# A change to a kernel

A Trainium2 kernel in raw Bass. Each change is traced through the code before it is run; then its result is given, and at the end why.

## The inputs

The reference program's inputs, by name, type and shape:

~~~text
x: float32 [3125, 128]
src: int32 [100000]
dst: int32 [100000]
edge_attr_32: float32 [100000, 32]
edge_type_8: int32 [100000]
edge_weight: float32 [100000]
L0_gnn_weight: float32 [128, 128]
L0_gnn_bias: float32 [128]
L0_gnn_bn_gamma: float32 [128]
L0_gnn_bn_beta: float32 [128]
L1_gnn_weight: float32 [8, 128, 128]
L2_gnn_att: float32 [8, 32]
L3_gnn_Wq: float32 [128, 128]
L3_gnn_bq: float32 [128]
L3_gnn_Wk: float32 [128, 128]
L3_gnn_bk: float32 [128]
L3_gnn_Wv: float32 [128, 128]
L3_gnn_bv: float32 [128]
L3_gnn_We: float32 [32, 8]
L3_gnn_be: float32 [8]
L3_gnn_Wo: float32 [128, 128]
L3_gnn_bo: float32 [128]
~~~

## The kernel

This version passes the check below. Parts that the changes do not touch are left out, as marked.

~~~python
import concourse.bass as bass
from concourse import mybir
from contextlib import ExitStack
F32 = mybir.dt.float32
BF16 = mybir.dt.bfloat16
I32 = mybir.dt.int32
ALU = mybir.AluOpType
ACT = mybir.ActivationFunctionType
AXX = mybir.AxisListType.X
ENG = mybir.EngineType
P = 128
N = 3125
F = 128
E = 100000
EF = 32
NREL = 8
HEADS = 8
HD = F // HEADS
NB = -(-N // P)
NBX = NB + 1
NLAST = N - (NB - 1) * P
NLAST16 = 48
EP = 125
EP16 = 112
EC = E // EP
REC = 16
D_, S_, T_, W_, POS_, EE_ = 0, 1, 2, 3, 4, 8
NKEY = 64
PADKEY = NKEY * NKEY - 1
BODY = 16
QUAD = 4
HALF = 8
T = -(-(E // P + 1 + NB) // BODY) * BODY
BODIES = T // BODY
FL = P + 1
CE = BODIES * FL
BIG = 1e30
LN_EPS = 1e-5
ATT = 16
ATT_BUFS = 5
ATT_STEPS = 2 * ATT_BUFS
ATT_ROUNDS = EC // ATT // ATT_STEPS
GROUPS = P * EC // P
MG_T = E // P
TC = -(-T // P)
MSG = F + 1
PLACES = P * T
NQ = T // QUAD
NH = T // HALF
T_FULL = -(-(E // P + 1 + NB - 1) // HALF) * HALF
NQ_FULL = T_FULL // QUAD
NH_FULL = T_FULL // HALF
RING = 6
SPAN = RING * HALF
QUADS = SPAN // QUAD
DEEP = 4
HOTS = 8
TURNED = 5
TURN_AHEAD = 3
ENDS = 6
AHEAD = 3
ROUNDS = T // SPAN
CHUNKS = SPAN // BODY
SETS = -(-BODIES // QUAD)
N_BASES = BODIES * (QUAD + 1)
REL_BUFS = 7
SET_AT = 4
END_AT = SET_AT + 4 * SETS + 4
N_FIRST = 1 + QUAD
N_CONSTS = 5 + 7 + 1 + 2 * HEADS
assert EP * EC == E and EC % (2 * ATT * ATT_BUFS) == 0 and NB % 2 == 1 and T * REC * 4 <= 56 * 1024
assert SPAN * 2 * F + QUAD * F + 2 * QUAD * HEADS <= T * REC and SPAN * (F + 1) + AHEAD * HALF + (TURNED + HOTS) * QUAD * F <= T * REC and ROUNDS * SPAN == T and RING % 2 == RING % AHEAD == 0
assert BODY * HEADS == P and CHUNKS == 3
def gnn(nc, a, out):
    ctx = ExitStack()
    with ctx:
        def sb(name, shape, dt=F32):
            return ctx.enter_context(nc.sbuf_tensor(name, shape, dt))
        def sem(name):
            return ctx.enter_context(nc.semaphore(name))
        def dram(name, shape, dt=F32):
            return nc.dram_tensor(name, shape, dt, kind="Internal").ap()
# ... lines 83 to 89 left out
        work = sb("work", [P, T * REC])
        scores = sb("scores", [P, T * HEADS])
        flags = sb("flags", [P, CE + 1], BF16)
        X = sb("X", [P, NB, F])
# ... lines 94 to 148 left out
        banks = ctx.enter_context(nc.psum_tensor("banks", [P, 8, QUAD * P], F32))
# ... lines 150 to 152 left out
        block_sums = banks[:, 0:7, :].rearrange("p b (q c) -> p (b q) c", c=P)
        N_OH = AHEAD * HALF * P
        onehot = arena[:, 0:N_OH].rearrange("p (a b c) -> p a b c", a=AHEAD, c=P)
        fields = arena[:, N_OH:N_OH + 5 * T].rearrange("p (a t) -> p a t", a=5)
        onehot_t = onehot[:, 2, :, :].rearrange("p (a b) c -> p a b c", b=QUAD)
        flat_acc_0 = acc[:, :, :].rearrange("p b f -> p (b f)")
        recs = work[:, 0:EC * REC].rearrange("p (c w) -> p c w", w=REC)
        H = work[:, 0:NB * F].rearrange("p (b f) -> p b f", f=F)
        H2 = work[:, NB * F:2 * NB * F].rearrange("p (b f) -> p b f", f=F)
        sc_t = scores[:, :].rearrange("p (t h) -> p t h", h=HEADS)
        msg_ring = work[:, 0:SPAN * MSG].rearrange("p (s w) -> p s w", w=MSG)
        msg_seq = work[:, 0:SPAN * MSG].rearrange("p (i s f) -> p i s f", i=RING, f=MSG)
        group_rows = [work[:, c * P * REC:(c + 1) * P * REC] for c in range(TC - 1)] + [
            attr[:, :, :, :].rearrange("p a b c -> p (a b c)")[:, 0:P * REC]]
        src_lo = flags[:, 0:2 * T].bitcast(F32)
        src_f = fields[:, 1, :]
        weight = fields[:, 3, :]
        src_local = work[:, SPAN * MSG:SPAN * MSG + AHEAD * HALF]
        oht0 = SPAN * MSG + AHEAD * HALF
        onehot_tq = work[:, oht0:oht0 + TURNED * QUAD * P].rearrange("p (r q c) -> p r q c", q=QUAD, c=P)
        ohq0 = oht0 + TURNED * QUAD * P
        onehot_q = work[:, ohq0:ohq0 + HOTS * QUAD * P].rearrange("p (r q c) -> p r q c", q=QUAD, c=P)
        quad_bank = [psA[:, 2 * i:2 * i + 2, :].rearrange("p a (b c) -> p (a b) c", c=P) for i in range(4)]
        ps_turn = [psT[:, 0, :, :], psT[:, 1, :, :], quad_bank[0], quad_bank[1]]
        ps_got = [psG[:, 0, :, :], psG[:, 1, :, :], quad_bank[2], quad_bank[3]]
        row_ring = work[:, 0:SPAN * F].rearrange("p (s w) -> p s w", w=F)
        gat_ring = work[:, 0:SPAN * (F + HEADS)].rearrange("p (s w) -> p s w", w=F + HEADS)
        kv_ring = work[:, 0:SPAN * 2 * F].rearrange("p (s w) -> p s w", w=2 * F)
        prod = work[:, SPAN * 2 * F:SPAN * 2 * F + QUAD * F]
        raw0 = SPAN * 2 * F + QUAD * F
        raws = work[:, raw0:raw0 + 2 * QUAD * HEADS].rearrange("p (a w) -> p a w", a=2)
        span_oh = arena[:, 0:SPAN * P].rearrange("p (q j c) -> p q j c", j=QUAD, c=P)
        spare = SPAN * P
        seg_a = arena[:, spare:spare + P]
        seg_b = arena[:, spare + P:spare + 2 * P]
        turned = arena[0:HEADS, spare + 2 * P:spare + 3 * P]
        sc_ring = arena[:, spare + 3 * P:spare + 6 * P].rearrange("p (c w) -> p c w", c=CHUNKS)
        spare += 6 * P
        ends_sel = arena[:, spare:spare + 2 * BODY].rearrange("p (a t) -> p a t", a=2)
        ends_in = arena[0:HEADS, spare + 2 * BODY:spare + 4 * BODY].rearrange("p (a t) -> p a t", a=2)
        carry = arena[0:HEADS, spare + 4 * BODY:spare + 6 * BODY + 1]
        carry_col = arena[:, spare + 6 * BODY + 2:spare + 6 * BODY + 4]
        rescale = arena[0:HEADS, spare + 6 * BODY + 4:spare + 6 * BODY + 7]
        flat_attr = attr[:, :, :, :].rearrange("p a b c -> p (a b c)")
        oht_ring = flat_attr[:, 0:2 * QUAD * P].rearrange("p (r q c) -> p r q c", q=QUAD, c=P)
        carry_exp = flat_attr[0:HEADS, 2 * QUAD * P:2 * QUAD * P + 2 * P].rearrange("p (a k) -> p a k", a=2)
        links = [flat_attr[0:HEADS, 1280 + i * T // 2:1280 + (i + 1) * T // 2].bitcast(BF16) for i in range(3)]
        first_local = flat_attr[0:HEADS, 1280 + 3 * T // 2:1280 + 3 * T // 2 + BODIES]
        turn_bank = psA[:, 0:2, :].rearrange("p a b -> p (a b)")
        link_bank = psA[:, 2:4, :].rearrange("p a b -> p (a b)")
        quad_sums = psA[:, 4:8, 0:F + HEADS]
        quad_bases = maps[:, 0:N_BASES].rearrange("p (c v) -> p c v", v=QUAD + 1)
        scan_in = [onehot[:, 0, 4 * i:4 * i + 4, :] for i in range(2)]
        scan_id = [onehot[:, 1, 4 * i:4 * i + 4, :] for i in range(2)]
        ids_row = [onehot[0:HEADS, 2, :, :].rearrange("p a b -> p (a b)")[:, 0:T],
                   onehot[0:HEADS, 0, :, :].rearrange("p a b -> p (a b)")[:, 0:T]]
        same_row = [onehot[0:HEADS, 1, :, :].rearrange("p a b -> p (a b)")[:, 0:T],
                    flat_acc_0[0:HEADS, T:2 * T]]
        rel_oh = arena[:, N_OH:N_OH + REL_BUFS * QUAD * P].rearrange("p (q j c) -> p q j c", j=QUAD, c=P)
        spare_bank = banks[:, 7, :]
        stage0 = 2 * NB * F
        rel_stage = work[:, stage0:stage0 + 2 * NREL * F].rearrange("p (r w) -> p r w", r=2)
        kv_stage = rel_stage[:, :, 0:2 * F]
        dst_i = scores[:, 0:EC].bitcast(I32)
        src_i = scores[:, EC:2 * EC].bitcast(I32)
        typ_i = scores[:, 2 * EC:3 * EC].bitcast(I32)
        w_in = scores[:, 3 * EC:4 * EC]
        key = scores[:, 4 * EC:5 * EC]
        hit = scores[:, 5 * EC:6 * EC]
        cnt = scores[:, 6 * EC:7 * EC]
        key_i = scores[:, 7 * EC:8 * EC].bitcast(I32)
        zeros = onehot[:, :, :, :].rearrange("p a b c -> p (a b c)")[:, 0:EC]
        place = onehot[:, :, :, :].rearrange("p a b c -> p (a b c)")[:, EC:2 * EC]
        flat_acc = acc[:, :, :].rearrange("p b f -> p (b f)")
        hits = hit, key_i.bitcast(F32), flat_acc[:, 0:EC]
        ranks = [psA[:, 4 * i:4 * i + 4, :].rearrange("p a b -> p (a b)")[:, 0:EC] for i in range(2)]
        unused = [hits[0], hits[1], flat_acc[:, 0:EC], flat_acc[:, 3 * T:3 * T + EC]]
        base_ps = psA[:, 2:4, :].rearrange("p a (b c) -> p (a b) c", c=P)
        ident = ident_w[:, HEADS:HEADS + P]
        place_i = acc[:, :, :].rearrange("p b f -> p (b f)")[:, 0:EC].bitcast(I32)
        sort_rec = acc[:, :, :].rearrange("p b f -> p (b f)")[:, EC:EC + HALF * REC].rearrange(
            "p (c w) -> p c w", w=REC)
        dst_id = acc[:, :, :].rearrange("p b f -> p (b f)")[:, 0:T]
        map_tmp = onehot[:, :, :, :].rearrange("p a b c -> p (a b c)")[:, 0:T]
        map_tmp2 = onehot[:, :, :, :].rearrange("p a b c -> p (a b c)")[:, T:2 * T]
        map_rhs = acc[:, :, :].rearrange("p b f -> p (b f)")[:, T:2 * T]
        tile_no = acc[:, :, :].rearrange("p b f -> p (b f)")[:, 2 * T:3 * T]
        tile_no_i = tile_no.bitcast(I32)
        place_t = acc[:, :, :].rearrange("p b f -> p (b f)")[:, 3 * T:4 * T].bitcast(I32)
        place_t2 = idx_a[:, 0:T]
        def bc(ap, n):
            return ap.rearrange("p (k o) -> p k o", o=1).to_broadcast([ap.shape[0], ap.shape[1], n])
        def rep(ap, n):
            return ap.rearrange("p (o k) -> p o k", o=1).to_broadcast([ap.shape[0], n, ap.shape[1]])
        def blocks_of(engine, row, first, n, top=NB):
            _, regs = nc.values_load_multi_w_load_instructions(
                maps[row:row + 1, bass.ds(first, n)], engines=[engine], min_val=0, max_val=top,
                skip_runtime_bounds_check_because="the tile map points to blocks 0 to NB")
            return regs
# ... lines 252 to 259 left out
        work_zero = sem("work_zero")
        work_free = sem("work_free")
        iota_set = sem("iota_set")
        dve_consts = sem("dve_consts")
        attr_in = [sem(f"attr_in{i}") for i in range(ATT_BUFS)]
        attr_t = sem("attr_t")
        attr_t_sb = sem("attr_t_sb")
        attr_mm = sem("attr_mm")
        bias_put = sem("bias_put")
        counts_set = sem("counts_set")
        base_mm = sem("base_mm")
        recs_set = sem("recs_set")
        rec_out = sem("rec_out")
        flag_set = sem("flag_set")
        so_tot = sem("so_tot")
        so_base = sem("so_base")
        so_place = sem("so_place")
        so_copy = sem("so_copy")
        so_sent = sem("so_sent")
        so_pass = sem("so_pass")
        so_in = sem("so_in")
        map_col = sem("map_col")
        map_mm = sem("map_mm")
        map_set = sem("map_set")
        gap_set = sem("gap_set")
        gap_out = sem("gap_out")
        tail_out = sem("tail_out")
        group_in = [sem(f"group_in{i}") for i in range(TC)]
        group_t = sem("group_t")
        field_copy = [sem(f"field_copy{i}") for i in range(2)]
        tiles_set = sem("tiles_set")
        quad_out = [sem(f"quad_out{i}") for i in range(QUADS)]
        quad_in = [sem(f"quad_in{i}") for i in range(QUADS)]
        msg_in = [sem(f"msg_in{i}") for i in range(RING)]
        oh_rdy = sem("oh_rdy")
        tr_done = sem("tr_done")
        oht_rdy = sem("oht_rdy")
        got = sem("got")
        pool_turns = sem("pool_turns")
        quad_rdy = sem("quad_rdy")
        prod_rdy = sem("prod_rdy")
        sum_rdy = sem("sum_rdy")
        agg = sem("agg")
        added = sem("added")
        acc_used = sem("acc_used")
        links_set = sem("links_set")
        sums_done = sem("sums_done")
        wgt_rdy = sem("wgt_rdy")
        ex_rdy = sem("ex_rdy")
        ids_wide = sem("ids_wide")
        ids_turned = sem("ids_turned")
        ids_copied = sem("ids_copied")
        tile_ends = sem("tile_ends")
        ends_copied = sem("ends_copied")
        tile_ends_rdy = sem("tile_ends_rdy")
        sc_turned = sem("sc_turned")
        ends_rdy = sem("ends_rdy")
        ends_mm = sem("ends_mm")
        carry_rdy = sem("carry_rdy")
        carry_mm = sem("carry_mm")
        diff_rdy = sem("diff_rdy")
        diff_turned = sem("diff_turned")
        rescale_exp = sem("rescale_exp")
        rescale_rdy = sem("rescale_rdy")
        rescale_turned = sem("rescale_turned")
        scaled = sem("scaled")
        src_sub = sem("src_sub")
        apart_rdy = sem("apart_rdy")
        centred = sem("centred")
        squared = sem("squared")
        ln_var = sem("ln_var")
        ln_sd = sem("ln_sd")
        h_rdy = sem("h_rdy")
        h_t = sem("h_t")
        h_t_sb = sem("h_t_sb")
        h_mm = sem("h_mm")
        h_out = sem("h_out")
        h_out_act = sem("h_out_act")
        tab_out = [sem(f"tab_out{i}") for i in range(2)]
        msgs_done = sem("msgs_done")
        bn_in = sem("bn_in")
        bn_mm = sem("bn_mm")
        bn_var = sem("bn_var")
        bn_sd = sem("bn_sd")
        out_done = sem("out_done")
        block = ctx.enter_context(nc.Block())
        at_agg = {"0b": 0, "1": T_FULL, "2": 2 * T_FULL, "3": 3 * T_FULL}
        at_added = {"2": 2 * HALF, "3": T_FULL + 4 * HALF}
        at_quad = {"0a": 0, "2": NQ_FULL, "3": 2 * NQ_FULL}
        at_got = at_quad
        at_oh = {"0a": 0, "0b": NQ_FULL, "1": NQ_FULL + NH_FULL, "2": 2 * NQ_FULL + NH_FULL,
                 "3": 3 * NQ_FULL + NH_FULL}
        at_turn = at_quad
        at_oht = at_quad
        quad_turns = [len(range(k, NQ_FULL, QUADS)) for k in range(QUADS)]
        at_in = {"1": 0, "2": 1, "3": 2}
        at_chunk = {"2": 0, "3": BODIES}
        at_scaled = {"2": 0, "3": 2 * (BODIES - 1)}
        squares_at = {1: 0, "bn": 2, 2: 4, 3: 6, 4: 8}
        tab_at = {0: (0, 0), 1: (13, 12), 2: (14, 13), 3: (27, 25)}
        def attr_rounds(engine, start, stop, first, second, steps=range(ATT_STEPS)):
            def round_(g):
                for i in steps:
                    first(g, i)
                    if start or i:
                        second(g, i - 1)
            if stop - start == 1:
                round_(start)
            else:
                with engine.Fori(start, stop) as g:
                    round_(g)
        def nodes_part(i):
            return slice(0, NB // 2) if i == 0 else slice(NB // 2, NB)
        def wait_if(engine, semaphore, value):
            if not (isinstance(value, int) and value == 0):
                engine.wait_ge(semaphore, value)
        def steps(body):
            for i in range(BODIES + 2):
                for k in range(4):
                    body(i, k, 4 * i + k, 0 < i <= BODIES)
        def field_out(copy, engine, i):
            engine.wait_ge(group_t, i + 1)
            k = min(P, T - (i // 4) * P)
            ts = slice((i // 4) * P, (i // 4) * P + k)
            ps = psT[:, i % 2, :, 0:k]
# ... lines 385 to 392 left out
        def pout(b):
            return psA[:, 4 * (b % 2):4 * (b % 2) + 4, :].rearrange("p a b -> p (a b)")
        @block.sync
        def _(sp):
            def edge_rows(dst, name, done):
                for rows in (slice(0, EP16), slice(EP16, EP)):
                    sp.dma_start(dst[rows, :], a[name].rearrange("(p c) -> p c", c=EC)[rows, :]).then_inc(done, 16)
            sp.wait_ge(pads_set, 1)
            edge_rows(dst_i, "dst", edges_in)
# ... lines 402 to 429 left out
            def load_half(first, h):
                sp.dma_start(msg_seq[:, h, :, :].rearrange("p s w -> p (s w)"),
                             msgs_p[:, bass.ds(first * MSG, HALF * MSG)]).then_inc(msg_in[h], 16)
# ... lines 433 to 457 left out
        def _(pool):
# ... lines 459 to 511 left out
            for c in range(TC):
                k = min(P, T - c * P)
                nc.gpsimd.indirect_dma_start(
                    group_rows[c][0:k, :], None, rec.rearrange("(g e) w -> g (e w)", e=P),
# ... lines 516 to 520 left out
            pool.wait_ge(tail_out, 16)
            for q in range(NQ_FULL):
                pool.wait_ge(quad_rdy, q + 1)
                for t in range(QUAD * q, QUAD * (q + 1)):
# ... lines 525 to 531 left out
            for i in range(2):
                pool.wait_ge(tab_out[i], 16 * tab_at[1][i])
            for q in range(NQ_FULL):
                if q >= QUADS:
                    pool.wait_ge(agg, at_agg["1"] + QUAD * (q + 1) - SPAN)
# ... lines 537 to 540 left out
            for n, table, ring in ((2, gat_table, gat_ring), (3, kv_table, kv_ring)):
# ... lines 542 to 546 left out
                for i in range(2):
                    pool.wait_ge(tab_out[i], 16 * tab_at[n][i])
                for q in range(NQ_FULL):
                    if q >= QUADS:
                        pool.wait_ge(agg, at_agg[f"{n}"] + QUAD * (q + 1) - SPAN)
# ... lines 552 to 556 left out
        def _(act):
# ... lines 558 to 566 left out
            def load(dst, src):
                act.dma_start(dst, src).then_inc(consts_in, 16)
# ... lines 569 to 573 left out
                for i, n in enumerate(("L0_gnn_bias", "L0_gnn_bn_gamma", "L0_gnn_bn_beta",
                                       "L3_gnn_bq", "L3_gnn_bk", "L3_gnn_bv", "L3_gnn_bo")):
                    load(vecs[:, i, :], a[n].rearrange("(o n) -> o n", o=1).to_broadcast([P, F]))
                load(be[:], a["L3_gnn_be"].rearrange("(o n) -> o n", o=1).to_broadcast([P, HEADS]))
                for h in range(HEADS):
                    for i in range(2):
                        load(att_col[HD * h:HD * (h + 1), i:i + 1],
                             a["L2_gnn_att"][h, HD * i:HD * (i + 1)].rearrange("(n o) -> n o", o=1))
            def squares(at):
                for i in range(2):
                    act.wait_ge(centred, at + i + 1)
                    nc.scalar.activation(H2[:, nodes_part(i), :], H[:, nodes_part(i), :], ACT.Square)\
                        .then_inc(squared, 1)
            def std(n):
                squares(squares_at[n])
                act.wait_ge(ln_var, n)
                nc.scalar.activation(col[:, 4, :], col[:, 3, :], ACT.Sqrt).then_inc(ln_sd, 1)
            def transpose_out(n, b):
                act.wait_ge(h_t, n * NB + b + 1)
                nc.scalar.activation(hT[:, b % 2, :], psT[:, b % 2, 0, :], ACT.Copy).then_inc(h_t_sb, 1)
            def soft_out(n, ex):
                ph = f"{n}"
                def turn_out(q):
                    act.wait_ge(tr_done, at_turn[ph] + q + 1)
                    nc.scalar.activation(oht_ring[:, q % 2, :, :], psT[:, q % 2, :, :], ACT.Copy).then_inc(oht_rdy, 1)
                def apart(q):
                    if q >= QUADS:
                        act.wait_ge(agg, at_agg[ph] + QUAD * (q + 1 - QUADS))
                    for t in range(QUAD * q, QUAD * q + QUAD):
                        ins = nc.scalar.activation(span_oh[:, q % QUADS, t % QUAD, :], iota[:, :], ACT.Abs,
                                                   bias=dst_local[:, t:t + 1], scale=-1.0)
                    ins.then_inc(apart_rdy, 1)
                def together(q):
                    act.wait_ge(apart_rdy, (n - 1) * NQ_FULL + q + 1)
                    nc.scalar.activation(span_oh[:, q % QUADS, :, :], span_oh[:, q % QUADS, :, :], ACT.Relu,
                                         bias=ones[:, 0:1], scale=-1.0).then_inc(oh_rdy, 1)
                def body(i, k, q, linking):
                    done = at_chunk[ph] + i
                    if linking and k == 3:
                        act.wait_ge(diff_turned, done)
                        nc.scalar.activation(ex((i - 1) % CHUNKS),
                                             link_bank[:, 64:64 + P].rearrange("p (t h) -> p t h", h=HEADS),
                                             ACT.Exp, scale=-1.0).then_inc(ex_rdy, 1)
                    if q + 3 < NQ_FULL:
                        apart(q + 3)
                    if q + 2 < NQ_FULL:
                        turn_out(q + 2)
                    if q + 3 < NQ_FULL:
                        together(q + 3)
                    if linking and k == 2:
                        act.wait_ge(diff_rdy, done)
                        nc.scalar.activation(rescale[:, 1:2], rescale[:, 0:1], ACT.Exp, scale=-1.0)\
                            .then_inc(rescale_exp, 1)
                for q in range(3):
                    apart(q)
                    together(q)
                turn_out(0)
                turn_out(1)
                steps(body)
            std(1)
            load_consts()
            transpose_out(0, 0)
            for b in range(NB):
                if b + 1 < NB:
                    transpose_out(0, b + 1)
                act.wait_ge(h_mm, b + 1)
                nc.scalar.activation(nodes[:, b, :], pout(b)[:, 0:F], ACT.Copy).then_inc(h_out, 1)
            act.wait_ge(work_zero, 1)
            def attr_out(g, i):
                act.wait_ge(attr_t, g * ATT_STEPS + (i + 1))
                if not isinstance(g, int) or i >= 2:
                    act.wait_ge(attr_mm, g * ATT_STEPS + (i - 1))
                nc.scalar.activation(onehot_t[:, i % 2, :, 0:EP], psT[:, i % 2, :, 0:EP], ACT.Copy)\
                    .then_inc(attr_t_sb, 1)
            def biases_out(g, i):
                act.wait_ge(attr_mm, g * ATT_STEPS + (i + 1))
                nc.scalar.activation(recs[0:EP, bass.ds(g * (ATT_STEPS * ATT) + i * ATT, ATT), EE_:EE_ + HEADS],
                                     psG[0:EP, i % 2, 0, :].rearrange("p (c h) -> p c h", h=HEADS), ACT.Copy)\
                    .then_inc(bias_put, 1)
            attr_rounds(act, 0, 1, attr_out, biases_out)
            attr_rounds(act, 1, ATT_ROUNDS, attr_out, biases_out)
            biases_out(ATT_ROUNDS - 1, ATT_STEPS - 1)
            for i in range(1, 4 * TC, 2):
                field_out(nc.scalar.copy, act, i)
            for q in range(NQ_FULL):
                act.wait_ge(tr_done, q + 1)
                if q >= TURNED:
                    act.wait_ge(got, q - TURNED + 1)
                nc.scalar.activation(onehot_tq[:, q % TURNED, :, :], ps_turn[q % DEEP], ACT.Copy).then_inc(oht_rdy, 1)
            squares(squares_at["bn"])
            act.wait_ge(bn_var, 1)
            nc.scalar.activation(bn[:, 2, :], bn[:, 1, :], ACT.Sqrt).then_inc(bn_sd, 1)
            std(2)
            transpose_out(1, 0)
            for b in range(NB):
                if b + 1 < NB:
                    transpose_out(1, b + 1)
                act.wait_ge(h_mm, NB + b + 1)
                if b >= 2:
                    act.wait_ge(tab_out[b % 2], 16 * (b // 2))
                nc.scalar.activation(rel_stage[:, b % 2, 0:512], pout(b)[:, 0:512], ACT.Copy)\
                    .then_inc(h_out_act, 1)
            def apart(q):
                if q >= REL_BUFS:
                    act.wait_ge(agg, at_agg["1"] + QUAD * (q - REL_BUFS + 1))
                for t in range(QUAD * q, QUAD * q + QUAD):
                    ins = nc.scalar.activation(rel_oh[:, q % REL_BUFS, t % QUAD, :], iota[:, :], ACT.Abs,
                                               bias=dst_local[:, t:t + 1], scale=-1.0)
                ins.then_inc(apart_rdy, 1)
            def together(q):
                act.wait_ge(apart_rdy, q + 1)
                nc.scalar.activation(rel_oh[:, q % REL_BUFS, :, :], rel_oh[:, q % REL_BUFS, :, :], ACT.Relu,
                                     bias=ones[:, 0:1], scale=-1.0).then_inc(oh_rdy, 1)
            def copy_ids(m):
                act.wait_ge(ids_turned, m + 1)
                nc.scalar.activation(scan_id[m % 2], spare_bank.rearrange("p (j c) -> p j c", c=P), ACT.Copy).then_inc(ids_copied, 1)
            apart(0)
            for q in range(NQ_FULL):
                if q + 1 < NQ_FULL:
                    apart(q + 1)
                together(q)
                at = q - SET_AT - QUAD
                if 0 <= at < QUAD * SETS and at % QUAD == 0:
                    copy_ids(at // QUAD)
            std(3)
# ... lines 699 to 708 left out
        def _(pe):
# ... lines 710 to 726 left out
            def soft_pass(n, rows, width, sum_rows):
                ph = f"{n}"
                def turn(q):
                    pe.wait_ge(oh_rdy, at_oh[ph] + q + 1)
                    for j in range(QUAD):
                        ins = nc.tensor.transpose(psT[:, q % 2, j, :], span_oh[:, q % QUADS, j, :], ident)
                    ins.then_inc(tr_done, 1)
                def fetch(q, blocks):
                    pe.wait_ge(oht_rdy, at_oht[ph] + q + 1)
                    pe.wait_ge(quad_rdy, at_quad[ph] + q - 1)
                    for j in range(QUAD):
                        ins = nc.tensor.matmul(psG[:, q % 2, j, 0:width], oht_ring[:, q % 2, j, :], rows(blocks[j]),
                                               start=True, stop=True)
                    ins.then_inc(got, 1)
                def zero_sums(first):
                    for h in range(2):
                        ins = nc.tensor.matmul(psA[:, 4 + 2 * h:6 + 2 * h, 0:F + HEADS], nil[:, 0:P],
                                               nil.rearrange("p (a w) -> p a w", a=2), start=first, stop=not first)
                    return ins
                def sum_quad(q, places):
                    pe.wait_ge(added, at_added[ph] + QUAD * q)
                    zero_sums(True)
                    pe.wait_ge(wgt_rdy, NQ_FULL * (n - 2) + q + 1)
                    for j in range(QUAD):
                        nc.tensor.matmul(quad_sums[:, bass.ds(places[j], 1), :], span_oh[:, q % QUADS, j, :],
                                         sum_rows(QUAD * (q % QUADS) + j), start=False, stop=False)
                    zero_sums(False).then_inc(agg, QUAD)
                held = {"blocks": blocks_of(ENG.PE, 0, 0, BODY)}
                def body(i, k, q, linking):
                    done = at_chunk[ph] + i
                    if linking and k == 0:
                        pe.wait_ge(quad_rdy, at_quad[ph] + min(q, NQ_FULL))
                        pe.wait_ge(diff_rdy, done - 1)
                        nc.tensor.transpose(turn_bank[:, 0:P], sc_ring[:, (i - 1) % CHUNKS, :], ident).then_inc(sc_turned, 1)
                    if q + 2 < NQ_FULL:
                        turn(q + 2)
                    if q + 1 < NQ_FULL:
                        if k == 3:
                            held["blocks"] = blocks_of(ENG.PE, 0, QUAD * (q + 1), BODY)
                        at = QUAD * ((k + 1) % 4)
                        fetch(q + 1, held["blocks"][at:at + QUAD])
                    if 0 <= q - 8 < NQ_FULL:
                        if k == 0:
                            held["places"] = blocks_of(ENG.PE, 64, QUAD * (q - 8), BODY, QUAD - 1)
                        sum_quad(q - 8, held["places"][QUAD * k:QUAD * k + QUAD])
                    if linking and k == 0:
                        pe.wait_ge(ends_rdy, done)
                        pe.wait_ge(rescale_turned, done - 1)
                        nc.tensor.matmul(link_bank[0:HEADS, 0:2 * BODY], head_sel[:],
                                         ends_sel.rearrange("p a t -> p (a t)"), start=True, stop=True)\
                            .then_inc(ends_mm, 1)
                    if linking and k == 1:
                        pe.wait_ge(carry_rdy, done)
                        for d in range(2):
                            ins = nc.tensor.matmul(link_bank[:, 32 + d:33 + d], carry_exp[:, d, :],
                                                   ones[0:HEADS, 0:1], start=True, stop=True)
                        ins.then_inc(carry_mm, 1)
                    if linking and k == 2:
                        pe.wait_ge(diff_rdy, done)
                        nc.tensor.transpose(link_bank[:, 64:64 + P], seg_a, ident).then_inc(diff_turned, 1)
                    if linking and k == 3:
                        pe.wait_ge(rescale_rdy, done)
                        pe.wait_ge(ex_rdy, done)
                        nc.tensor.matmul(link_bank[:, 192:192 + HEADS], turned, ident[0:HEADS, 0:HEADS],
                                         start=True, stop=True).then_inc(rescale_turned, 1)
# ... lines 792 to 795 left out
            def zero_blocks(first):
                for i in range(7):
                    ins = nc.tensor.matmul(banks[:, i, :], nil[:, 0:P], rep(nil[:, 0:P], QUAD), start=first, stop=not first)
                return ins
# ... lines 800 to 803 left out
            def attr_transposes(g, i):
                pe.wait_ge(attr_in[i % ATT_BUFS], g * 32 + 16 * (1 + i // ATT_BUFS))
                for j in range(QUAD):
                    ins = nc.tensor.transpose(
                        psT[:, i % 2, j, 0:EP],
                        attr[0:EP, i % ATT_BUFS, 4 * j:4 * j + 4, :].rearrange("p c f -> p (c f)"),
                        ident[0:EP, 0:EP])
                ins.then_inc(attr_t, 1)
            def bias_products(g, i):
                pe.wait_ge(attr_t_sb, g * ATT_STEPS + (i + 1))
                for j in range(QUAD):
                    k = QUAD * HEADS
                    ins = nc.tensor.matmul(psG[0:EP, i % 2, 0, k * j:k * (j + 1)], onehot_t[:, i % 2, j, 0:EP],
                                           we_blk[:], start=True, stop=True)
                ins.then_inc(attr_mm, 1)
# ... lines 819 to 847 left out
            for m in range(2):
                pe.wait_ge(map_col, 3 + m)
                if m == 0:
                    for c in range(TC):
                        k = min(P, T - c * P)
                        nc.tensor.matmul(psG[0:k, 1, 3, c:c + 1], map_tmp[0:NBX, c * P:c * P + k], shift[:],
                                         start=True, stop=True)
# ... lines 855 to 860 left out
            for i in range(4 * TC):
                c, k = i // 4, min(P, T - (i // 4) * P)
                if i % 4 == 0:
                    pe.wait_ge(group_in[c], 16)
# ... lines 865 to 871 left out
            def turn(q):
                pe.wait_ge(oh_rdy, q + 1)
                if q >= DEEP:
                    pe.wait_ge(oht_rdy, q - DEEP + 1)
                for j in range(QUAD):
                    ins = nc.tensor.transpose(ps_turn[q % DEEP][:, j, :], onehot_q[:, q % HOTS, j, :], ident)
                ins.then_inc(tr_done, 1)
            for q in range(TURN_AHEAD):
                turn(q)
            for q in range(NQ_FULL):
                if q % QUAD == 0:
                    regs = blocks_of(ENG.PE, 0, q * QUAD, BODY)
                if q + TURN_AHEAD < NQ_FULL:
                    turn(q + TURN_AHEAD)
                pe.wait_ge(oht_rdy, q + 1)
# ... lines 887 to 891 left out
                ins.then_inc(got, 1)
            pe.wait_ge(quad_rdy, NQ_FULL)
            zero_blocks(True)
            for h in range(NH_FULL):
# ... lines 896 to 905 left out
            for i, src in enumerate((H, H2)):
                if i == 0:
                    pe.wait_ge(bn_in, 1)
                for b in range(NB):
                    if i == 1 and b in (0, nodes_part(1).start):
                        pe.wait_ge(squared, squares_at["bn"] + (1 if b == 0 else 2))
                    k = NLAST if b == NB - 1 else P
# ... lines 913 to 917 left out
            def turn_ids(m):
                pe.wait_ge(ids_wide, m + 1)
                pe.wait_ge(ids_copied, m)
                for j in range(min(QUAD, BODIES - QUAD * m)):
                    ins = nc.tensor.transpose(spare_bank[:, j * P:(j + 1) * P], scan_in[m % 2][:, j, :], ident)
                ins.then_inc(ids_turned, 1)
            def spread_ends(i):
                row, half = (0, 0, P - 1, P - 1, 0)[i], slice((i % 2) * (T // 2), (i % 2 + 1) * (T // 2))
                pe.wait_ge(ids_copied, SETS)
                pe.wait_ge(ends_copied, i)
                what = dst_id[:, half] if i < 4 else dst_local[:, 0:T:BODY]
                nc.tensor.matmul(spare_bank[0:HEADS, 0:what.shape[1]], ident[:, row:row + 1].to_broadcast([P, HEADS]), what,
                                 start=True, stop=True).then_inc(tile_ends, 1)
            pe.wait_ge(h_out, 2 * NB)
            pe.wait_ge(h_out_act, NB)
            zero_blocks(True)
            for q in range(NQ_FULL):
                if q % QUAD == 0:
                    blocks = blocks_of(ENG.PE, 0, QUAD * q, BODY)
# ... lines 937 to 954 left out
        def _(dve):
            V = nc.vector
            def drain():
                dve.drain()
# ... lines 959 to 976 left out
            def block_out(n, b, put):
                dve.wait_ge(h_mm, n * NB + b + 1)
                put(b, pout(b)).then_inc(h_out, 1)
            def soft_pass(n, f0, weights, score):
                ph, d0 = f"{n}", (F if f0 == 0 else 0)
                def segments(ch):
                    dve.wait_ge(sc_turned, ch + (at_chunk[ph] + 1))
                    starts = flags[:, ch * FL:(ch + 1) * FL]
                    V.tensor_tensor_scan(seg_a, starts[:, 0:P], turn_bank[:, 0:P], -BIG, ALU.add, ALU.max)
                    drain()
                    V.tensor_tensor_scan(seg_b[:, ::-1], starts[:, 1:FL][:, ::-1], seg_a[:, ::-1], -BIG, ALU.add, ALU.max)
                    drain()
                    V.tensor_tensor(ends_sel, rep(tile_sel[:], 2), bc(seg_b[:, ::P - 1], BODY), ALU.mult)\
                        .then_inc(ends_rdy, 1)
                def carries(ch):
                    dve.wait_ge(ends_mm, ch + (at_chunk[ph] + 1))
                    lk, through, back = (row[:, ch * BODY:(ch + 1) * BODY] for row in links)
                    V.tensor_tensor(ends_in[:, 1, :], link_bank[0:HEADS, BODY:2 * BODY], lk, ALU.add)
# ... lines 995 to 1006 left out
                def shifts(ch):
                    dve.wait_ge(carry_mm, ch + (at_chunk[ph] + 1))
                    starts = flags[:, ch * FL:(ch + 1) * FL]
                    V.tensor_copy(carry_col, link_bank[:, 32:34])
                    if n == 2:
                        V.tensor_scalar(rescale[:, 2:3], carry[:, 0:1], 0.0, None, ALU.max)
                    drain()
                    V.tensor_tensor_scan(seg_a, starts[:, 0:P], seg_b, carry_col[:, 0:1], ALU.add, ALU.max)
                    drain()
                    V.tensor_tensor_scan(seg_b[:, ::-1], starts[:, 1:FL][:, ::-1], seg_a[:, ::-1], carry_col[:, 1:2], ALU.add, ALU.max)
                    drain()
                    if n == 2:
                        V.scalar_tensor_tensor(seg_a, seg_b, 0.0, turn_bank[:, 0:P], ALU.max, ALU.subtract)
                        V.scalar_tensor_tensor(rescale[:, 0:1], seg_b[0:HEADS, 0:1], 0.0, rescale[:, 2:3],
                                               ALU.max, ALU.subtract).then_inc(diff_rdy, 1)
                    else:
                        V.tensor_tensor(seg_a, seg_b, turn_bank[:, 0:P], ALU.subtract)
                        V.tensor_tensor(rescale[:, 0:1], seg_b[0:HEADS, 0:1], carry[:, 0:1], ALU.subtract)\
                            .then_inc(diff_rdy, 1)
                def rescales(ch):
                    dve.wait_ge(rescale_exp, ch + (at_chunk[ph] + 1))
                    at = first_local[:, ch:ch + 1]
                    V.tensor_scalar(turned, iota[0:HEADS, :], at, rescale[:, 1:2], ALU.is_equal, ALU.mult)
                    drain()
                    V.scalar_tensor_tensor(turned, iota[0:HEADS, :], at, turned, ALU.not_equal, ALU.add)\
                        .then_inc(rescale_rdy, 1)
                pieces = (segments, carries, shifts, rescales)
                def scale_first(ch, block):
                    dve.wait_ge(rescale_turned, ch + (at_chunk[ph] + 1))
                    dve.wait_ge(added, ch * BODY + at_added[ph])
                    by = link_bank[:, 192:192 + HEADS]
                    rows = acc[:, bass.ds(block, 1), f0:f0 + F].rearrange("p o (h d) -> p (o h) d", d=HD)
                    V.tensor_tensor(rows, rows, bc(by, HD), ALU.mult).then_inc(scaled, 1)
                    den = acc[:, bass.ds(block, 1), d0:d0 + HEADS]
                    V.tensor_tensor(den, den, by.rearrange("p (o h) -> p o h", o=1), ALU.mult).then_inc(scaled, 1)
                def add_quad(q, base):
                    dve.wait_ge(agg, q * QUAD + (at_agg[ph] + QUAD))
                    dve.wait_ge(added, q * QUAD + at_added[ph])
                    at = acc[:, bass.ds(base, QUAD), :]
                    V.tensor_tensor(at, at, quad_sums, ALU.add).then_inc(added, QUAD)
                held = {}
                def body(i, k, q, linking):
                    if 0 <= q - 9 < NQ_FULL:
                        if k == 1:
                            held["bases"] = blocks_of(ENG.DVE, 96, (i - 2) * (QUAD + 1), QUAD, NBX - QUAD)
                            if i > 2:
                                dve.wait_ge(scaled, at_scaled[ph] + 2 * (i - 2))
                        add_quad(q - 9, held["bases"][(k - 1) % 4])
                    if k == 0 and i > 2:
                        scale_first(i - 2, blocks_of(ENG.DVE, 96, (i - 3) * (QUAD + 1) + QUAD, 1)[0])
                    if 0 <= q - 8 < NQ_FULL:
                        dve.wait_ge(ex_rdy, at_chunk[ph] + i - 1)
                        rows, ex = weights(QUAD * ((q - 8) % QUADS))
                        rows = rows.rearrange("p s (h d) -> p s h d", d=HD)
                        V.tensor_tensor(rows, rows, ex.rearrange("p s (h o) -> p s h o", o=1)
                                        .to_broadcast([P, QUAD, HEADS, HD]), ALU.mult).then_inc(wgt_rdy, 1)
                    if q < NQ_FULL:
                        dve.wait_ge(got, at_got[ph] + q + 1)
                        dve.wait_ge(quad_in[q % QUADS], 16 * QUAD * (at_in[ph] * quad_turns[q % QUADS] + q // QUADS + 1))
                        score(q, sc_ring[:, i % CHUNKS, QUAD * HEADS * k:QUAD * HEADS * (k + 1)])
                    if linking:
                        pieces[k](i - 1)
                V.memset(carry[:, :], -BIG)
                drain()
                steps(body)
                dve.wait_ge(added, at_added[ph] + T_FULL)
            def shares(eps_op, f0):
                den, d0 = H2[:, :, 0:HEADS], (F if f0 == 0 else 0)
                V.tensor_scalar(den, acc[:, 0:NB, d0:d0 + HEADS], 1e-10, None, eps_op)
                drain()
                V.reciprocal(den, den)
                drain()
                V.tensor_tensor(H.rearrange("p b (h d) -> p b h d", d=HD),
                                acc[:, 0:NB, f0:f0 + F].rearrange("p b (h d) -> p b h d", d=HD),
                                den.rearrange("p b (h o) -> p b h o", o=1).to_broadcast([P, NB, HEADS, HD]), ALU.mult)\
                    .then_inc(acc_used, 1)
            V.memset(dst_i, PADKEY)
            V.memset(src_i, PADKEY).then_inc(pads_set, 1)
            V.memset(X[:, NB - 1, :], 0.0)
            V.memset(we_blk[:], 0.0).then_inc(pads_set, 1)
            V.memset(typ_i, 0)
            V.memset(nxt[:], PADKEY)
            V.memset(w_in, 0.0).then_inc(pads_set, 1)
            V.memset(ones[:], 1.0)
            V.memset(nil[:], 0.0)
            V.memset(nodes[:, NB, :], 0.0)
            V.memset(s_dst[:, NB, :], 0.0)
            V.memset(zeros, 0.0)
            V.memset(place, 0.0)
            V.memset(vio[:], 0.0)
            V.memset(dst_local[:, T:T + BODY], -1.0)
            V.memset(idx_a[:, T:T + BODY], 0)
            V.memset(idx_b[:, T:T + BODY], 0)
            dve.wait_ge(iota_set, 10)
            V.tensor_copy(iota[:], iota_i[:])
            V.tensor_copy(map_rhs, tile_no_i)
            drain()
            V.tensor_copy(tile_no, map_rhs)
            V.tensor_scalar(thr[:], iota[:, 0:NKEY], float(P), None, ALU.mult)
            V.tensor_copy(node_no[:], node_no_i[:]).then_inc(dve_consts, 1)
            dve.wait_ge(x_in, 48)
            layernorm(1)
            drain()
# ... lines 1110 to 1189 left out
            def places(n):
                with dve.Fori(0, n) as b:
                    V.tensor_scalar(hit, key, iota[:, bass.ds(b, 1)], None, ALU.is_equal)
                    drain()
                    V.tensor_tensor_scan(cnt, hit, zeros, base[:, bass.ds(b, 1)], ALU.add, ALU.add)
                    drain()
                    V.tensor_tensor(cnt, cnt, hit, ALU.mult)
                    drain()
                    V.tensor_tensor(place, place, cnt, ALU.add)
                    drain()
# ... lines 1200 to 1246 left out
            for m in range(2):
# ... lines 1248 to 1255 left out
                if m == 0:
                    for c in range(TC):
                        k = min(P, T - c * P)
                        V.scalar_tensor_tensor(group_f[0:k, c:c + 1], node_no[0:k, :], float(c * P),
                                               psG[0:k, 1, 3, c:c + 1], ALU.add, ALU.add)
                    drain()
                    for c in range(TC):
                        k = min(P, T - c * P)
                        V.tensor_scalar(group_i[0:k, c:c + 1], group_f[0:k, c:c + 1], float(GROUPS - 1), None, ALU.min)
                    V.tensor_copy(vio[:, 1:2], zeros[:, 0:1]).then_inc(map_set, 1)
                for c in range(2):
# ... lines 1267 to 1270 left out
                    if m == 0:
                        V.tensor_scalar(map_tmp2[:, c * NH:(c + 1) * NH], ps[:, ::QUAD], float(NBX - QUAD), None, ALU.min)
                drain()
                if m == 1:
# ... lines 1275 to 1280 left out
                V.tensor_copy(quad_bases[96:P, :, 0:QUAD],
                              map_tmp2[96:P, 0:NQ].rearrange("p (c v) -> p c v", v=QUAD))
                V.tensor_scalar(quad_bases[96:P, 0:BODIES - 1, QUAD], block_lo[96:P, BODY:T:BODY], 1.0 / P, None,
                                ALU.mult)
                drain()
# ... lines 1286 to 1293 left out
            V.tensor_copy(place_t, fields[:, 4, :])
            V.tensor_scalar(map_rhs, src_f, float(NB * P - 1), None, ALU.min)
            V.tensor_scalar(dst_id, fields[:, 0, :], 1.0, None, ALU.add)
            drain()
# ... lines 1298 to 1318 left out
            def hot_deep(q):
                if q >= HOTS:
                    dve.wait_ge(tr_done, q - HOTS + 1)
                V.tensor_tensor(onehot_q[:, q % HOTS, :, :], rep(iota[:, :], QUAD),
                                bc(dst_local[:, QUAD * q:QUAD * q + QUAD], P), ALU.is_equal).then_inc(oh_rdy, 1)
            for q in range(HOTS - 1):
                hot_deep(q)
            for q in range(NQ_FULL):
                if q + HOTS - 1 < NQ_FULL:
                    hot_deep(q + HOTS - 1)
                k = QUAD * (q % QUADS)
# ... lines 1330 to 1336 left out
            dve.wait_ge(msgs_done, 1)
            V.tensor_scalar(idx_a[:, 0:T], src_f, float(NB * P - 1), None, ALU.min)
            def prepare(h):
                b = h % AHEAD
                local = src_local[:, b * HALF:(b + 1) * HALF]
                dve.wait_ge(msg_in[h % RING], 16 * (h // RING + 1))
                V.tensor_tensor(local, msg_seq[:, h % RING, :, F], block_lo[:, HALF * h:HALF * h + HALF], ALU.subtract)\
                    .then_inc(src_sub, 1)
                dve.wait_ge(src_sub, h + 1)
                V.tensor_tensor(onehot[:, b, :, :], rep(iota[:, :], HALF), bc(local, P), ALU.is_equal).then_inc(oh_rdy, 1)
# ... lines 1347 to 1376 left out
            def rel_out(b, ps):
                if b >= 2:
                    dve.wait_ge(tab_out[b % 2], 16 * (b // 2))
                return V.tensor_copy(rel_stage[:, b % 2, 512:1024], ps[:, 512:1024])
            for b in range(NB):
                block_out(1, b, rel_out)
            def widen(m):
                k = min(QUAD, BODIES - QUAD * m)
                V.tensor_copy(scan_in[m % 2][:, 0:k, :].rearrange("p a (t h) -> p (a t) h", h=HEADS),
                              bc(dst_id[:, QUAD * BODY * m:BODY * (QUAD * m + k)], HEADS)).then_inc(ids_wide, 1)
            def compare_ids(m):
                k = min(QUAD, BODIES - QUAD * m)
                dve.wait_ge(ids_copied, m + 1)
                V.tensor_tensor(fl_c[:, QUAD * m:QUAD * m + k, 1:P], scan_id[m % 2][:, 0:k, 1:P],
                                scan_id[m % 2][:, 0:k, 0:P - 1], ALU.not_equal)
                if m + 2 < SETS:
                    widen(m + 2)
# ... lines 1394 to 1430 left out
            def gat_out(b, ps):
                V.tensor_copy(H2[:, b, 0:HEADS], ps[:, 0:HEADS])
                return V.tensor_copy(s_dst[:, b, :], ps[:, HEADS:2 * HEADS])
            for b in range(NB):
                block_out(2, b, gat_out)
            def gat_score(q, to):
                r = q % QUADS
                raw = raws[:, q % 2, :].rearrange("p (s h) -> p s h", h=HEADS)
                V.tensor_tensor(raw, psG[:, q % 2, :, 0:HEADS], gat_ring[:, QUAD * r:QUAD * r + QUAD, F:F + HEADS], ALU.add)\
                    .then_inc(sum_rdy, 1)
                dve.wait_ge(sum_rdy, q + 1)
                V.scalar_tensor_tensor(to, raws[:, q % 2, :], 0.2, raws[:, q % 2, :], ALU.mult, ALU.max)\
                    .then_inc(quad_rdy, 1)
# ... lines 1444 to 1449 left out
            def kv_out(b, ps):
                if b >= 2:
                    dve.wait_ge(tab_out[b % 2], 16 * (b // 2 + tab_at[2][b % 2]))
                V.tensor_tensor(nodes[:, b, :], ps[:, 0:F], vecs[:, 3, :], ALU.add)
                return V.tensor_tensor(kv_stage[:, b % 2, :], ps[:, F:3 * F],
                                       vecs[:, 4:6, :].rearrange("p a f -> p (a f)"), ALU.add)
            for b in range(NB):
                block_out(3, b, kv_out)
            def kv_score(q, to):
                r, raw = q % QUADS, raws[:, q % 2, :]
                V.tensor_tensor(prod.rearrange("p (s w) -> p s w", w=F), psG[:, q % 2, :, :],
                                kv_ring[:, QUAD * r:QUAD * r + QUAD, 0:F], ALU.mult).then_inc(prod_rdy, 1)
                dve.wait_ge(prod_rdy, q + 1)
                V.tensor_reduce(raw, prod.rearrange("p (s d) -> p s d", d=HD), AXX, ALU.add).then_inc(sum_rdy, 1)
                dve.wait_ge(sum_rdy, NQ_FULL + q + 1)
                V.scalar_tensor_tensor(to, raw, float(HD) ** -0.5, scores[:, QUAD * HEADS * q:QUAD * HEADS * (q + 1)],
                                       ALU.mult, ALU.add).then_inc(quad_rdy, 1)
# ... lines 1467 to 1472 left out
_INS = ["x", "src", "dst", "edge_attr_32", "edge_type_8", "edge_weight", "L0_gnn_weight", "L0_gnn_bias",
        "L0_gnn_bn_gamma", "L0_gnn_bn_beta", "L1_gnn_weight", "L2_gnn_att", "L3_gnn_Wq", "L3_gnn_bq",
        "L3_gnn_Wk", "L3_gnn_bk", "L3_gnn_Wv", "L3_gnn_bv", "L3_gnn_We", "L3_gnn_be", "L3_gnn_Wo", "L3_gnn_bo"]
def kernel(**inputs):
# ... lines 1477 to 1481 left out
    for name in _INS:
        arr = np.ascontiguousarray(inputs[name])
        arrays[f"in_{name}"] = arr
        args[name] = nc.dram_tensor(f"in_{name}", arr.shape, mybir.dt.from_np(arr.dtype), kind="ExternalInput").ap()
    out = nc.dram_tensor("out_x", (N, F), F32, kind="ExternalOutput").ap()
# ... lines 1487 to 1490 left out
~~~

## The check

Each version is built for the chip and then run in the instruction-level simulator with its race detector on. The run must end, and the outputs must be finite and agree with the reference within bounds. A version can fail by a data race, a semaphore race, a deadlock, NaN or inf, wrong values, a read of memory that it has not written, or a refusal by the build. The simulator fills memory that was never written with NaN and refuses most reads of bytes that still belong to an earlier tile.

## Change 1, to the kernel above

~~~diff
--- before.py
+++ after.py
@@ -199,6 +199,7 @@
         links = [flat_attr[0:HEADS, 1280 + i * T // 2:1280 + (i + 1) * T // 2].bitcast(BF16) for i in range(3)]
         first_local = flat_attr[0:HEADS, 1280 + 3 * T // 2:1280 + 3 * T // 2 + BODIES]
         turn_bank = psA[:, 0:2, :].rearrange("p a b -> p (a b)")
+        ex_bank = turn_bank[:, P:P + 2 * QUAD * HEADS]
         link_bank = psA[:, 2:4, :].rearrange("p a b -> p (a b)")
         quad_sums = psA[:, 4:8, 0:F + HEADS]
         quad_bases = maps[:, 0:N_BASES].rearrange("p (c v) -> p c v", v=QUAD + 1)
@@ -306,6 +307,7 @@
         sums_done = sem("sums_done")
         wgt_rdy = sem("wgt_rdy")
         ex_rdy = sem("ex_rdy")
+        ex_copied = sem("ex_copied")
         ids_wide = sem("ids_wide")
         ids_turned = sem("ids_turned")
         ids_copied = sem("ids_copied")
@@ -620,6 +622,13 @@
                         turn_out(q + 2)
                     if q + 3 < NQ_FULL:
                         together(q + 3)
+                    if k == 1 and i > 1:
+                        act.wait_ge(ends_rdy, min(done, at_chunk[ph] + BODIES))
+                        if i > 2:
+                            act.wait_ge(wgt_rdy, NQ_FULL * (n - 2) + 4 * (i - 2))
+                        nc.scalar.activation(ex_bank.rearrange("p (t h) -> p t h", h=HEADS),
+                                             ex((i - 2) % CHUNKS)[:, 2 * QUAD:BODY, :], ACT.Copy)\
+                            .then_inc(ex_copied, 1)
                     if linking and k == 2:
                         act.wait_ge(diff_rdy, done)
                         nc.scalar.activation(rescale[:, 1:2], rescale[:, 0:1], ACT.Exp, scale=-1.0)\
@@ -1057,6 +1066,9 @@
                     if 0 <= q - 8 < NQ_FULL:
                         dve.wait_ge(ex_rdy, at_chunk[ph] + i - 1)
                         rows, ex = weights(QUAD * ((q - 8) % QUADS))
+                        if k > 1:
+                            dve.wait_ge(ex_copied, at_chunk[ph] + i - 1)
+                            ex = ex_bank[:, QUAD * HEADS * (k - 2):QUAD * HEADS * (k - 1)].rearrange("p (s h) -> p s h", h=HEADS)
                         rows = rows.rearrange("p s (h d) -> p s h d", d=HD)
                         V.tensor_tensor(rows, rows, ex.rearrange("p s (h o) -> p s h o", o=1)
                                         .to_broadcast([P, QUAD, HEADS, HD]), ALU.mult).then_inc(wgt_rdy, 1)
~~~

### Trace

1. Hunks in order.
 - `ex_bank = turn_bank[:, P:P + 2 * QUAD * HEADS]`: columns 128 to 191 of `turn_bank`, fp32 [P, 64].
 - New semaphore `ex_copied`.
 - ACT, `soft_out`, k == 1 and i > 1: waits `ends_rdy` and, for i > 2, `wgt_rdy`, then copies `ex((i - 2) % CHUNKS)[:, 8:16, :]` into `ex_bank` and increments `ex_copied`.
 - DVE, `soft_pass`, k > 1: waits `ex_copied` and takes `ex` from `ex_bank`.

2. Constants: T = 816, BODIES = 51, T_FULL = 808, NQ_FULL = 202. `steps` runs i = 0..52; linking holds for 1..51. `quad_bank` splits each `psA` row into two 128-column blocks, so a row is 256 floats and `turn_bank` (two rows) is one 2 KiB bank. `link_bank` and `quad_sums` lie in other banks.

3. Operands. ACT writes fp32 to PSUM, which is allowed. The DVE multiply has `rows` in SBUF and one PSUM input, `ex_bank`. The Trainium skill's PSUM page allows at most one, so this is legal. The k == 2 slice is columns 0:32 and k == 3 is 32:64, matching tiles 8..11 and 12..15.

4. Counts. Pass 2 makes copies at i = 2..52, which is 51 increments, equal to `at_chunk["3"]`. Trip i waits for i - 1, and the copy of trip i is the (i - 1)th. These agree.

5. Can PE, ACT and DVE meet in this bank? PE's transpose into `turn_bank[:, 0:P]` at (i, k=0) raises `sc_turned`; `segments` follows it and raises `ends_rdy` to i, for which ACT waits. DVE's `carries` reads `link_bank` in its printed line; some of its lines are left out. `shifts` reads `turn_bank` at k = 2, after that step's weight has waited for `ex_copied`. So ACT's write lies between the two DVE readers.

6. Does PE's next transpose overtake the k = 3 read of `ex_bank`? For i + 1 = 51 the wait is `min(204, 202)`, met by the score at (50, k=1), and `diff_rdy` 50 is met at (50, k=2). Those two waits alone leave the k = 3 read open. But PE earlier runs `sum_quad(195)` at step 203, which waits `wgt_rdy` 196, the weight of (50, k=3). That closes it, and the same wait serves every earlier trip.

7. Overwriting `ex_bank`: at i = 3 ACT waits `wgt_rdy` 4, all weights of i = 2. At i = 52 it waits 200, the weight of (51, k=3), which follows `shifts(50)`. Both hold.

8. Could the waits form a cycle? At step 4i + 1 ACT needs `segments(i - 1)`. DVE reaches it with `got` 4i + 1, from `fetch(4i)`, whose `oht_rdy` ACT raised at step 4i - 2; `ex_rdy` i - 1 came from (i - 1, k=3). `apart(4i + 4)` needs aggregation of quad 4i - 8, weighted at DVE step 4i. None depends on a later ACT instruction, so no cycle appears.

9. The copy reads bytes that ACT's own Exp wrote. What orders Exp's completion before that read? The same engine's issue order does not establish it: `apart` and `together` are both on ACT, and `together` waits `apart_rdy`. Trip i = 2: Exp of chunk 0 at (1, k=3) raises `ex_rdy` to 1. DVE at (2, k=0) waits `ex_rdy` 1, then runs `segments(1)`, raising `ends_rdy` to 2, for which ACT waits. The path is closed. Trip 27 has it likewise: `ex_rdy` 26, then `ends_rdy` 27.

10. Last trip, i = 52: `min(done, at_chunk[ph] + BODIES)` lowers the wait to `ends_rdy` 51, raised by `segments(50)` at (51, k=0), where DVE had waited only for `ex_rdy` 50. The copy reads chunk 50, slots 40..47, whose Exp is at (51, k=3) and raises `ex_rdy` to 51. `wgt_rdy` 200 comes from the weight at (51, k=3), which again waited only `ex_rdy` 50. No `turn_out`, `apart` or `together` runs at q = 207..209, since all are past 202, and linking is false at i = 52. The Exp and the copy are therefore consecutive ACT instructions, a write then a read of the same SBUF bytes, with neither wait covering the Exp's completion. This happens in both passes.

11. Does it matter that nothing uses that last copy? At i = 52, q - 8 = 202 and 203 fail the range test, so values are unaffected. The two accesses remain unordered all the same.

12. Weighing. Slots, banks, counts and progress hold. The fault met first is the read-after-write on `ex` at i = 52 of pass 2, present on every schedule because no semaphore covers it. The forecast is a data race; the remaining doubt is whether the detector accepts queue order between two ACT instructions, which the kernel's own `apart_rdy` wait speaks against.

Verdict before the run: it fails with a data race (chance of passing: 16 in 100).

### Result

The version failed with a data race.

~~~text
RaceCondition: Single-core race (core 0)
READ(work) without proper synchronization with prior op WRITE(work) which is Activation instruction #2877, but this READ is only synchronized with Activation instructions through #2875.
Prior Instruction I-16014 : ACT Activation wait:S[diff_turned]>=51 out=[dt.float32@work_set+4480:[[13056, 128], [136, 16], [1, 8]]] in=[dt.float32@banks_set+576:[[4096, 128], [1, 128]], 0, -1, 0] func=ActivationFunctionType.Exp  update:S[ex_rdy]++1
Current Instruction I-16017 : ACT Activation wait:S[wgt_rdy]>=200 out=[dt.float32@banks_set+128:[[4096, 128], [1, 64]]] in=[dt.float32@work_set+5568:[[13056, 128], [136, 8], [1, 8]], 0, 1, 0] func=ActivationFunctionType.Copy  update:S[ex_copied]++1
~~~

## Trying a fix

Step 10 finds this: the prior WRITE is chunk 50's Exp, waiting `diff_turned` 51, and the READ is the copy of i = 52, waiting `wgt_rdy` 200. Per step 11 nothing uses that copy, so the repair ends copies at trip 51 and counts 50 per pass.

~~~diff
--- before.py
+++ after.py
@@ -623,6 +623,6 @@
                     if q + 3 < NQ_FULL:
                         together(q + 3)
-                    if k == 1 and i > 1:
-                        act.wait_ge(ends_rdy, min(done, at_chunk[ph] + BODIES))
+                    if k == 1 and 1 < i <= BODIES:
+                        act.wait_ge(ends_rdy, done)
                         if i > 2:
                             act.wait_ge(wgt_rdy, NQ_FULL * (n - 2) + 4 * (i - 2))
@@ -1068,5 +1068,5 @@
                         rows, ex = weights(QUAD * ((q - 8) % QUADS))
                         if k > 1:
-                            dve.wait_ge(ex_copied, at_chunk[ph] + i - 1)
+                            dve.wait_ge(ex_copied, (BODIES - 1) * (n - 2) + i - 1)
                             ex = ex_bank[:, QUAD * HEADS * (k - 2):QUAD * HEADS * (k - 1)].rearrange("p (s h) -> p s h", h=HEADS)
                         rows = rows.rearrange("p s (h d) -> p s h d", d=HD)
~~~

Copies now run at i = 2..51. Each reads a chunk whose Exp is covered by `ex_rdy` i - 1 and then `ends_rdy` i. DVE uses `ex_bank` only through (51, k=3), so no reader loses its copy. The new risk is the count: pass 2 ends at 50, and pass 3 waits 50 + i - 1, which matches. A fault in left-out lines, hidden by this early stop, is the main remaining doubt. Chance of passing: 88 in 100.

The patched version passed the check.

The run confirms that the patched version passes the check; it was not run on a chip. The patch cures the fault for the check by removing the copy whose read was uncovered, with no wait added. It gives up only the last copy of each pass, which no weight step reads. The lowered base, 50 for pass 3, was tested together with the range condition, so neither hunk is proven alone. The printed code shows no other place to mend.

## Why change 1 failed

The deciding rule comes from the message: ACT queue order does not order a write before a later read. In the passing kernel DVE's weight steps wait for `ex_rdy` before they read what an Exp wrote, and no weight step reads slots 40..47 of chunk 50, which the last copy read.

The Trainium skill's Vector engine page reports stale same-engine reads, including a ScalarE accumulator output used as the next operation's scale. Here, however, no weight step reads the last copy, so this pair should not harm a chip's result; not run.

On a chip. Only the checker objects to this; by the code and the pages no harm to the result on a chip follows (not run).

The trace in hindsight. Step 10 decided it; step 9 asked the right question and showed, on trips 2 and 27, the path that covers the earlier copies. The message settles the doubt of step 12: queue order between two ACT instructions is not accepted. It reports pass 2. The failing run did not reach pass 3; there step 10 rests on the same printed waits, while the `ex` argument passed to `soft_out` stands in left-out lines. The patched version ran through both passes. Step 5 leaned partly on left-out lines of `carries`.

To carry over. When an instruction is added that reads what its own engine wrote, check on every trip that a wait or an explicit drain covers the writer's completion. The last trip, where a clamped wait such as `min(done, ...)` no longer advances, needs its own check. Check also whether the last instance has a reader at all. If it is dropped, recount each later pass that waits on its semaphore.
